# A change to a kernel

A Trainium2 kernel in raw Bass. Each change is traced through the code before it is run; then its result is given, and at the end why.

## The inputs

From the reference program:

~~~python
kernel_name = 'mk_prb_d2_jaxref_r8_78e25d'
~~~

The reference program's inputs, by name, type and shape:

~~~text
L0_attn_x: float32 [8, 256, 256]
L0_attn_Wq: float32 [256, 256]
L0_attn_Wk: float32 [256, 256]
L0_attn_Wv: float32 [256, 256]
L0_attn_Wo: float32 [256, 256]
L0_ffn_gate_w: float32 [8, 256]
L0_ffn_shared_wg: float32 [352, 256]
L0_ffn_shared_wu: float32 [352, 256]
L0_ffn_shared_wd: float32 [256, 352]
L0_ffn_exp_wg: float32 [8, 176, 256]
L0_ffn_exp_wu: float32 [8, 176, 256]
L0_ffn_exp_wd: float32 [8, 256, 176]
L1_attn_W_d_q: float32 [85, 256]
L1_attn_b_d_q: float32 [85]
L1_attn_q_norm_g: float32 [85]
L1_attn_q_norm_b: float32 [85]
L1_attn_W_u_q: float32 [256, 85]
L1_attn_b_u_q: float32 [256]
L1_attn_W_d_kv: float32 [136, 256]
L1_attn_b_d_kv: float32 [136]
L1_attn_kv_norm_g: float32 [128]
L1_attn_kv_norm_b: float32 [128]
L1_attn_W_u_kv: float32 [384, 128]
L1_attn_b_u_kv: float32 [384]
L1_attn_W_o: float32 [256, 256]
L1_attn_b_o: float32 [256]
L1_ffn_gate_W_packed: int32 [2048, 128]
L1_ffn_gate_scales: float32 [2048, 8]
L1_ffn_up_W_packed: int32 [2048, 128]
L1_ffn_up_scales: float32 [2048, 8]
L1_ffn_down_W_packed: int32 [256, 1024]
L1_ffn_down_scales: float32 [256, 64]
~~~

## The kernel

This version passes the check below. Parts that the changes do not touch are left out, as marked.

~~~python
from contextlib import ExitStack
import concourse.bass as bass
from concourse import mybir
F32 = mybir.dt.float32
F32R = mybir.dt.float32r
BF16 = mybir.dt.bfloat16
F16 = mybir.dt.float16
I32 = mybir.dt.int32
U16 = mybir.dt.uint16
U32 = mybir.dt.uint32
ALU = mybir.AluOpType
ACT = mybir.ActivationFunctionType
AX = mybir.AxisListType
P = 128
D = 256
KD = D // P
BATCHES, SEQ = 8, 256
TOKENS = BATCHES * SEQ
NT = 512
G = TOKENS // NT
EPS = 1e-5
E_FF, N_EXP, SH_FF = 176, 8, 352
T0 = 3
ST_M = [128, 128, SH_FF - 256]
SU_W = SH_FF + N_EXP
HALVES, HG = 2, 2
# ... lines 27 to 32 stand in the diff
ROUTE_SCALE = 2.5
DENOM = float(D) ** 0.5 / SEQ
MLP = 2048
T1 = MLP // P
# ... lines 37 to 48 left out
O_QKV = 3 * KD * D
# ... lines 50 to 55 left out
PIECES0 = [(0, 896), (896, O_SD), (O_SD, O_E)] + [(O_E + e * E_COLS, O_E + (e + 1) * E_COLS) for e in range(N_EXP)]
R_MASK = P
R_DESC = R_MASK + N_EXP * TT
R_START = R_DESC + N_EXP
# ... lines 60 to 68 stand in the diff
A_O = A_UKV + 2 * D
WA_COLS = A_O + KD * D
NS = 4
STAGE = E_COLS
EARLY, TURN_W = 13, 15
# ... lines 74 to 82 stand in the diff
                       mask_c, route_c, q4, s4, x1s, w4s, xs0, xs1, ys0, ys1, out):
    ctx = ExitStack()
    with ctx:
        def sb(name, shape, dt, where=ctx):
            return where.enter_context(nc.sbuf_tensor(name, shape, dt))
        def sem(name):
            return ctx.enter_context(nc.semaphore(name))
# ... lines 90 to 92 left out
        tok = sb("tok", [P, 3, 4, D], F32, ct)
        lgt0 = sb("lgt0", [P, NT], F32, ct)
        ct.close()
        ah = sb("ah", [P, WA_COLS], F32R)
        al = sb("al", [P, WA_COLS], F32R)
# ... lines 98 to 103 left out
        w_at = sb("w_at", [1, HALVES, 24], I32)
# ... lines 105 to 118 left out
        xh = sb("xh", [P, KD, NT], F32R)
        xl = sb("xl", [P, KD, NT], F32R)
# ... lines 121 to 129 left out
        c0 = ExitStack()
        cl = ExitStack()
        late = sb("late", [P, 2 * O_QKV], F32, cl)
# ... lines 133 to 149 stand in the diff
        mvx = sb("mvx", [P, G, 4, 2], F32, c0)
        sdx = sb("sdx", [P, G + 1, 4], F32, c0)
        rsx = sb("rsx", [P, G, 4], F32, c0)
        pick = sb("pick", [P, 2, N_EXP * TT], F32, c0)
# ... lines 154 to 157 left out
        xn = sb("xn", [P, 4, D], F32, c0)
        lgt1 = sb("lgt1", [P, NT], F32, c0)
        cv = ExitStack()
        hth = sb("hth", [P, 2, D], F32R, cv)
# ... lines 162 to 167 stand in the diff
        c0.close()
# ... lines 169 to 210 left out
        ring = [ctx.enter_context(nc.psum_tensor(f"ring{i}", [P, NT], F32)) for i in range(4)]
# ... lines 212 to 218 left out
        s_stage = [sem(f"weights_in{i}") for i in range(NS)]
        s_whi = sem("weights_hi")
        s_wlo = [sem(f"weights_split{i}") for i in range(2)]
# ... lines 222 to 226 left out
        s_rstd, s_xn, s_xh, s_xl = map(sem, ("inverse_deviation", "normed", "normed_hi", "normed_split"))
# ... lines 228 to 231 left out
        s_lgt, s_lg, s_sig, s_rt, s_pfx = map(sem, ("logit_rows", "logits", "scores", "route_steps", "counts"))
# ... lines 233 to 235 left out
        s_egu, s_sil, s_eh, s_eth, s_hth, s_htl, s_ey, s_yo = map(
# ... lines 237 to 239 left out
        s_gat = [sem(f"rows_back{i}") for i in range(4)]
# ... lines 241 to 245 left out
        s_words = [sem(f'words_in{i}') for i in range(2)]
# ... lines 247 to 253 stand in the diff
                  "latents_normed", "latents_turned", "latents_affine", "latents_hi", "latents_split"))
        s_qkv, s_vb, s_turnw, s_spread = map(sem, ("qkv", "v_biased", "rotary_in_weights", "spread_ready"))
# ... lines 256 to 328 left out
        half = O_QKV // 2
# ... lines 330 to 335 left out
        def staged(n):
            if n < EARLY:
                return stage[:, n % NS, 0:pieces[n][0].shape[1]]
# ... lines 339 to 356 stand in the diff
            def tokens_in(g):
                sp.dma_start(token_rows(g), xtok[:, 4 * g:4 * g + 4, :]).then_inc(s_tok[g], 16)
            def piece(n):
                if NS <= n < EARLY:
                    sp.wait_ge(s_wlo[n % 2], lo_of[n % 2].index(n - NS) + 1)
                sp.dma_start(staged(n), pieces[n][0]).then_inc(s_stage[n % NS], 16)
            def x_in(n):
                src = xT[:, :, n * NT:(n + 1) * NT] if n < G else x1_at(n - G)
                sp.dma_start(xg(n), src).then_inc(s_x[n % 2], 16)
# ... lines 366 to 370 left out
            def codes_in(n):
                if n >= 2:
                    sp.wait_ge(s_bits, 4 * (n - 1))
                sp.dma_start(words[:, n % 2, :], q4[:, n, :]).then_inc(s_words[n % 2], 16)
            def scales_in(n):
                if n >= 2:
                    sp.wait_ge(s_w4, 4 * (n - 1))
                sp.dma_start(scl[:, n % 2, :], s4[:, n, :]).then_inc(s_scl[n % 2], 16)
# ... lines 379 to 390 stand in the diff
                h = pp // PAIRS
# ... lines 392 to 407 left out
            def small_in():
                sp.dma_start(bc[:, :], biasc.partition_broadcast(P)).then_inc(s_bc, 16)
                for t, src in ((bv[:, :], biasv.partition_broadcast(P)), (gb[:, :], cols), (bout[:, :], bo), (spreadf[:, :], spread_c), (ident[:, :], identb_c.bitcast(BF16)),
                               (maskq[:, :], mask_c[0].bitcast(BF16)), (maskk[:, :], mask_c[1].bitcast(BF16))):
                    sp.dma_start(t, src).then_inc(s_const, 16)
# ... lines 413 to 424 left out
            for t, src in ((ones, ones_c), (rc, route_c)):
                sp.dma_start(t[:, :], src).then_inc(s_const, 16)
# ... lines 427 to 436 left out
            for i in range(2):
                sp.wait_ge(s_wlo[i], len([n for n in lo_of[i] if n < EARLY]))
            for n in range(2):
# ... lines 440 to 458 stand in the diff
                turned = turned_in(q)
                if turned is not None and turned + 2 < HALVES * PAIRS:
# ... lines 461 to 468 stand in the diff
                    x1_out(3)
                if q == 4:
                    sp.wait_ge(s_out, 16 * G)
# ... lines 472 to 498 stand in the diff
                    rows = slice(8 * m, 8 * m + 8)
                    def q_slots(part):
# ... lines 501 to 519 left out
            for n in range(G, 2 * G + 1):
# ... lines 521 to 525 left out
                        x_in(n + 1)
# ... lines 527 to 534 stand in the diff
            def prod(o, lo_hi_w, x_hi, x_lo, first, last):
                w_hi, w_lo = lo_hi_w
                pe.matmul(o, w_hi, x_hi, start=first, stop=False, skip_group_check=True)
                pe.matmul(o, w_lo, x_hi, start=False, stop=False, skip_group_check=True)
                return pe.matmul(o, w_hi, x_lo, start=False, stop=last, skip_group_check=True)
            def ln_mean(n):
                m = n - G
                pe.wait_ge(s_cadd, 4 * (m + 1))
                if n > G:
                    pe.wait_ge(s_vb, 2 * m)
# ... lines 545 to 552 left out
            def normed(n):
                pe.wait_ge(s_xl, n - G + 1)
                pe.wait_ge(s_xh, n - G + 1)
            def back(c):
                pe.wait_ge(s_cw, 2 * (c + 1))
                if c == 0:
                    pe.wait_ge(s_rt, ROUTE_STEPS * HALVES)
# ... lines 560 to 564 left out
            def down(tile_no, col, rows, last, first=False):
                pe.wait_ge(s_hl, tile_no + 1)
                th, tl = h_parts(tile_no)
                for m in range(KD):
                    s = slice(col + m * P, col + (m + 1) * P)
                    mm = prod(acc[:, m, :], (wh[0:rows, s], wl[0:rows, s]), th[0:rows, :], tl[0:rows, :],
                              first, last)
                mm.then_inc(s_dn, 1)
# ... lines 573 to 591 left out
            def counts(h):
                pe.wait_ge(s_rt, ROUTE_STEPS * h + 12)
                if h == 0:
                    pe.wait_ge(s_const, 32)
                n = N_EXP * TT
                pe.matmul(count_bank(h)[:, 0:n], rc[:, 0:P], rt[:, 4, :], start=True, stop=True, skip_group_check=True)
                pe.matmul(count_bank(h)[:, n:2 * n], ones[:, :], rt[:, 4, :], start=True, stop=True,
                          skip_group_check=True).then_inc(s_pfx, 1)
            def qkv(g, m, j):
                which, bank, done = ((2, (0, 3), s_v), (1, (1, 0), s_k), (0, (2, 1), s_q))[j]
# ... lines 602 to 642 left out
            def turn_rows(pp):
# ... lines 644 to 646 left out
                else:
                    pe.wait_ge(s_h, T0 * G)
                for t in range(pair_tiles(pp)):
                    for k in range(KD):
                        mm = pe.transpose(ring[2][:, t * D + k * P:t * D + (k + 1) * P],
# ... lines 652 to 658 stand in the diff
                pe.wait_ge(s_xtl, pp + 1)
# ... lines 660 to 662 left out
                for k in range(KD):
                    tok = slice(t * D + k * P, t * D + (k + 1) * P)
# ... lines 665 to 680 left out
            def expert_out(q, at):
# ... lines 682 to 686 left out
                for c in range(2):
                    tok = slice(c * P, (c + 1) * P)
                    gi, go = hth[0:E_CH, q % 2, tok], htl[0:E_CH, q % 2, tok]
                    cols = bass.ds(at + (O_E + 4 * E_FF + c * D), D)
                    pe.matmul(o, gi, wh[0:E_CH, cols], start=c == 0, stop=False, skip_group_check=True)
# ... lines 692 to 697 stand in the diff
            pe.wait_ge(s_wlo[1], 1)
            qkv(0, 0, 0)
# ... lines 700 to 711 stand in the diff
                shared(g, 0)
# ... lines 713 to 717 left out
                if g == 0:
                    pe.wait_ge(s_wlo[0], 3)
# ... lines 720 to 723 left out
                else:
                    for i in range(2):
                        pe.wait_ge(s_wlo[i], len([n for n in lo_of[i] if n < EARLY]))
# ... lines 727 to 731 left out
            for q in range(HALVES * TILES):
                expert_in(q, at[q])
                if q + 1 < HALVES * TILES:
                    if q + 1 == TILES:
                        pe.wait_ge(s_rt, ROUTE_STEPS * HALVES)
# ... lines 737 to 754 left out
                    ln_var(G)
# ... lines 756 to 779 stand in the diff
                    pe.transpose(ring[2][0:D_QR, t * P:(t + 1) * P], cn[:, t, 0:D_QR], identf[:, :])
                    mm = pe.transpose(ring[2][:, SEQ + t * P:SEQ + (t + 1) * P], cn[:, t, D_QR:], identf[:, :])
# ... lines 782 to 789 left out
            def up_k(nb):
# ... lines 791 to 793 left out
                for m in range(KD):
                    s = slice(A_UKV + m * P, A_UKV + (m + 1) * P)
                    o = ring[2][:, m * SEQ:(m + 1) * SEQ]
                    for part in (cth, ctl):
                        pe.matmul(o, spread[0:D_QR, :], part[0:D_QR, 0, :], start=part is cth, stop=False,
                                  skip_group_check=True)
# ... lines 800 to 811 left out
            def scores(nb, *fills):
                for j in fills:
# ... lines 814 to 827 left out
                    for n, h in enumerate(heads):
                        o = ring[j % 2][:, n * width:(n + 1) * width]
                        pe.matmul(o, qT[0:SLOT, h, i * P:(i + 1) * P], kT[0:SLOT, h, 0:width], start=True, stop=False,
                                  skip_group_check=True)
                        mm = pe.matmul(o[:, i * P:(i + 1) * P], ident[:, :], maskq[:, :], start=False, stop=True,
                                       skip_group_check=True)
# ... lines 834 to 841 left out
            def probs(nb, *fills):
                for f in fills:
# ... lines 844 to 853 left out
                    for n, h in enumerate(heads):
# ... lines 855 to 857 left out
                        mm = pe.matmul(o[:, 0:P], ident[:, :], maskk[:, :], start=False, stop=True,
                                       skip_group_check=True)
                    mm.then_inc(s_sT, 1)
            def values(nb, hg):
# ... lines 862 to 872 left out
                for i in range(2):
                    for hn in range(4):
                        o = bank[:, (4 * i + hn) * 51:(4 * i + hn + 1) * 51]
                        for kt in range(i + 1):
# ... lines 877 to 881 left out
                            pe.matmul(o, ph[:, slot, col:col + P], vv, start=kt == 0, stop=False,
                                      skip_group_check=True)
                            mm = pe.matmul(o, pl[:, slot, col:col + P], vv, start=False, stop=kt == i,
                                           skip_group_check=True)
# ... lines 886 to 893 left out
            def project(nb):
                g, hb = nb // 2, nb % 2
                pe.wait_ge(s_yl, nb + 1)
                for m in range(KD):
                    for k in range(KD):
                        s = w0k(A_O, D, k, m * P, (m + 1) * P)
                        mm = prod(acc[:, m, hb * SEQ:(hb + 1) * SEQ], (ah[:, s], al[:, s]), yh[:, k, :],
                                  yl[:, k, :], False, False)
                mm.then_inc(s_ao, 1)
# ... lines 903 to 909 stand in the diff
            for g in range(G):
# ... lines 911 to 920 stand in the diff
                    half1(g, t, 0).then_inc(s_gate, 1)
                def up1(t):
                    n = T0 * G + g * T1 + t
                    pe.wait_ge(s_h, n)
                    half1(g, t, 1).then_inc(s_gu, 1)
# ... lines 926 to 935 stand in the diff
                gate1(1)
# ... lines 937 to 1043 left out
        def _(a):
# ... lines 1045 to 1054 left out
            def weights(*which):
                for n in which:
                    a.wait_ge(s_stage[n % NS], 16 * (n // NS + 1))
                    if n == TURNED:
                        a.wait_ge(s_turnw, 3)
                    a.activation(pieces[n][1], staged(n), ACT.Copy).then_inc(s_whi, 1)
            def scales_hi(n):
                a.wait_ge(s_scl[n % 2], 16 * (n // 2 + 1))
                a.activation(scl_h[:, n % 2, :], scl[:, n % 2, :], ACT.Copy, scale=F4_UNIT).then_inc(s_sclh, 1)
# ... lines 1064 to 1068 left out
            def split_h(n, rows):
                a.wait_ge(s_h, n + 1)
                if n >= 3:
                    a.wait_ge(s_dn, h_before(n) + 1)
                if n < T0 * G and n % T0 == 1:
                    a.wait_ge(s_oproj, n // T0 + 1)
                a.activation(h_parts(n)[0][0:rows, :], hf[0:rows, n % 2, :], ACT.Copy).then_inc(s_hh, 1)
# ... lines 1076 to 1112 left out
            def gated_hi(q):
# ... lines 1114 to 1116 left out
                if q >= 2:
                    a.wait_ge(s_ey, q - 1)
                a.activation(hth[0:E_CH, q % 2, :], turned_bank(q), ACT.Copy).then_inc(
                    s_hth, 1)
            def expert_rows(pp):
                n = pair_tiles(pp)
                a.wait_ge(s_ey, TILES * (pp // PAIRS) + 2 * (pp % PAIRS) + n)
# ... lines 1124 to 1134 left out
            for g in range(G):
# ... lines 1136 to 1139 left out
                if g == 0:
# ... lines 1141 to 1148 stand in the diff
                        logit_rows(g)
                    activate(n, ring[gate_bank(t)], ST_M[t], ACT.Silu)
# ... lines 1151 to 1165 left out
            for q in range(HALVES * TILES):
# ... lines 1167 to 1169 left out
                if q >= 1:
# ... lines 1171 to 1180 stand in the diff
                    weights(14)
                if q == TILES + 15:
# ... lines 1183 to 1189 stand in the diff
            gated_hi(HALVES * TILES - 1)
            expert_rows(HALVES * PAIRS - 2)
            expert_rows(HALVES * PAIRS - 1)
            for done in s_yd:
                a.wait_ge(done, 16 * PAIRS)
# ... lines 1195 to 1207 left out
            def q_first(nb):
# ... lines 1209 to 1211 left out
                else:
                    for done in s_slot:
                        a.wait_ge(done, SLOTS * nb)
# ... lines 1215 to 1232 left out
            def place_max(nb):
                a.wait_ge(s_mtr, nb + 1)
                a.activation(mT[0:2 * H, :], ring[3][:, :].bitcast(BF16)[0:2 * H, 0:SEQ], ACT.Copy).then_inc(s_mT, 1)
# ... lines 1236 to 1257 left out
            for g in range(G):
# ... lines 1259 to 1264 left out
                        exponentials(nb, f)
# ... lines 1266 to 1273 stand in the diff
                hi(0)
# ... lines 1275 to 1297 left out
                gelu(7)
# ... lines 1299 to 1304 stand in the diff
                gelu(8)
# ... lines 1306 to 1338 left out
        def _(pool):
            def low(dst, src, hi):
                return pool.tensor_tensor(dst, src, hi.bitcast(F32), ALU.subtract)
            def split_h(n, rows):
                pool.wait_ge(s_hh, n + 1)
                th, tl = h_parts(n)
                low(tl[0:rows, :], hf[0:rows, n % 2, :], th[0:rows, :]).then_inc(s_hl, 1)
            def weights(*which):
                for n in which:
                    pool.wait_ge(s_whi, n + 1)
                    low(pieces[n][2], staged(n), pieces[n][1]).then_inc(s_wlo[1], 1)
            def w4_parts(k):
                n = k // 2
                pool.wait_ge(s_code, k + 1)
                pool.wait_ge(s_scll, n + 1)
                if k >= 2:
                    pool.wait_ge(s_w4out[k % 2], 32 * n)
                w = code[:, k % 2, :].bitcast(F16)
                pool.tensor_tensor(w4h[:, k % 2, :], w, scl_h[:, n % 2, :], ALU.mult).then_inc(s_w4, 1)
                pool.tensor_tensor(w4l[:, k % 2, :], w, scl[:, n % 2, :], ALU.mult).then_inc(s_w4, 1)
            def rows_out_to(h, *tiles):
                pool.wait_ge(s_rt, ROUTE_STEPS * h + 28)
                pool.wait_ge(s_fill[h], 16)
                for i in tiles:
                    for a in range(2):
                        pool.indirect_dma_start(xs_d[h][:, :], bass.IndirectOffsetOnAxis(ap=slot[:, h, a, i:i + 1], axis=0),
                                                tokens(HG * h + i // 4, i % 4), None).then_inc(s_disp[h], 16)
            def rows_back(c):
                h, i = c // TT, c % TT
                if c in (0, 4):
                    for done in s_yd:
                        pool.wait_ge(done, 16 * PAIRS // 2 * (1 if c == 0 else HALVES))
                if c == 0:
                    for done in s_fill:
                        pool.wait_ge(done, 16)
                elif c < 3:
                    pool.wait_ge(s_dn, T0 * G)
                elif c == 3:
                    pool.wait_ge(s_disp[1], 16 * 2 * TT)
                else:
                    pool.wait_ge(s_cbt, c // 4 * 4)
                    if c >= 8:
                        pool.wait_ge(s_plp, 16 * (c // 4 - 1))
                        pool.wait_ge(s_pld, 8 * (c // 4 - 1))
                for a in range(2):
                    pool.indirect_dma_start(back_rows(c)[:, a, :], None, ys_d[h][:, :],
                                            bass.IndirectOffsetOnAxis(ap=slot[:, h, a, i:i + 1], axis=0)).then_inc(
                        s_gat[c % 4], 16)
# ... lines 1387 to 1390 left out
            split_h(1, ST_M[1])
            split_h(2, ST_M[2])
            weights(7, 9)
# ... lines 1394 to 1433 stand in the diff
            pool.wait_ge(s_prep, SETUP0 + 2)
            pool.memset(kT[SLOT:SLOT + 2, :, :], 1.0).then_inc(s_prep, 1)
            pool.wait_ge(s_prep, SETUP0 + SETUP1)
            def split_values(nb):
                if nb:
                    pool.wait_ge(s_y, 4 * nb)
                pool.wait_ge(s_vb, nb + 1)
# ... lines 1441 to 1449 left out
            for g in range(G):
# ... lines 1451 to 1462 left out
                for t in range(4):
                    if t == 3:
                        split_values(b0)
                    split_h(n0 + t, P)
                    for c in more[t:t + 1]:
                        rows_back(c)
# ... lines 1469 to 1474 stand in the diff
                split_h(n0 + 8, P)
                probs_lo(b0, 9, 10)
                split_h(n0 + 9, P)
# ... lines 1478 to 1487 left out
        def _(v):
            def sub(dst, src, hi):
                return v.tensor_tensor(dst, src, hi.bitcast(F32), ALU.subtract)
            def ln_centre(n):
                v.wait_ge(s_cadd, 4 * (n - G + 1))
                v.wait_ge(s_mean, n - G + 1)
                if n == G:
                    v.wait_ge(s_gu, T0 * G)
                mean = ln_bank(n).unsqueeze(1).to_broadcast([P, KD, NT])
                v.tensor_tensor(xc[:, :, :], xg(n), mean, ALU.subtract).then_inc(s_xc, 1)
            def ln_inverse(n, *quarters):
                for i in quarters:
                    v.wait_ge(s_std, n - G + 1)
                    cols = slice(i * P, (i + 1) * P)
                    v.reciprocal(std_of(n)[:, cols], std_of(n)[:, cols]).then_inc(s_rstd, 1)
# ... lines 1503 to 1506 left out
            def ln_lo(n):
                v.wait_ge(s_xh, n - G + 1)
                sub(xl[:, :, :], xc[:, :, :], xh[:, :, :]).then_inc(s_xl, 1)
            def weights(*which):
                for n in which:
                    v.wait_ge(s_whi, n + 1)
                    sub(pieces[n][2], staged(n), pieces[n][1]).then_inc(s_wlo[0], 1)
# ... lines 1514 to 1573 left out
            def offsets(h):
                r, n = ROUTE_STEPS * h, N_EXP * TT
                tot, incl = rt[:, 5, :], rt[:, 6, :]
                size, base, end = filled[:, 0, :], filled[:, 1, :], filled[:, 2, :]
                v.wait_ge(s_pfx, h + 1)
                v.tensor_scalar(tot, count_bank(h)[:, n:2 * n], float(D), None, ALU.mult).then_inc(s_rt, 1)
                v.wait_ge(s_rt, r + 16)
                v.tensor_tensor_scan(incl, rc[:, R_MASK:R_MASK + n], tot, 0.0, ALU.mult, ALU.add).then_inc(s_rt, 1)
                v.wait_ge(s_rt, r + 17)
                v.tensor_scalar(size, ei(incl)[:, :, TT - 1], ROUND, None, ALU.add).then_inc(s_rt, 1)
                v.wait_ge(s_rt, r + 18)
                v.tensor_scalar(size.bitcast(U32), size.bitcast(U32), 0xFFFFFFFF - (P - 1), None,
                                ALU.bitwise_and).then_inc(s_rt, 1)
                v.wait_ge(s_rt, r + 19)
                v.tensor_scalar(base, size, float(2 ** 23), None, ALU.subtract).then_inc(s_rt, 1)
                v.wait_ge(s_rt, r + 20)
                v.tensor_tensor_scan(end, unit[:, :].to_broadcast([P, N_EXP]), base, 0.0, ALU.mult,
                                     ALU.add).then_inc(s_rt, 1)
                v.wait_ge(s_rt, r + 21)
                v.tensor_tensor(base, end, base, ALU.subtract).then_inc(s_rt, 1)
# ... lines 1594 to 1656 left out
            def weigh_rows(c):
                h, i = c // TT, c % TT
                rows = back_rows(c)
                v.wait_ge(s_gat[c % 4], 32 * (c // 4 + 1))
                v.tensor_scalar(rows[:, 0, :], rows[:, 0, :], share[:, h, 0, i:i + 1], None, ALU.mult).then_inc(s_cw, 1)
                v.wait_ge(s_cw, 2 * c + 1)
                v.scalar_tensor_tensor(out=rows[:, 1, :], in0=rows[:, 1, :], scalar=share[:, h, 1, i:i + 1],
                                       in1=rows[:, 0, :], op0=ALU.mult, op1=ALU.add).then_inc(s_cw, 1)
# ... lines 1665 to 1680 left out
            def code_bits(k):
# ... lines 1682 to 1690 left out
                if j == 0:
                    v.wait_ge(s_sclh, n + 1)
                    v.scalar_tensor_tensor(out=scl[:, n % 2, :], in0=scl[:, n % 2, :], scalar=F4_UNIT,
                                           in1=scl_h[:, n % 2, :], op0=ALU.mult, op1=ALU.subtract).then_inc(s_scll, 1)
            def code_join(k):
                j = k % 2
                v.wait_ge(s_bits, 2 * k + 2)
                if k >= 2:
                    v.wait_ge(s_w4, 2 * (k - 1))
                v.tensor_tensor(code[:, j, :], mag[:, :], sign[:, :], ALU.bitwise_or).then_inc(s_code, 1)
            def gated(n, bank, rows):
                v.wait_ge(s_act, n + 1)
                if n % T0 == 0:
                    v.wait_ge(s_vhl, 2 * (n // T0) + 2)
# ... lines 1705 to 1710 left out
            def codes(k):
                code_bits(k)
                code_join(k)
# ... lines 1714 to 1719 left out
            weights(2)
            v.wait_ge(s_prep, SETUP0)
            for g in range(G):
# ... lines 1723 to 1740 stand in the diff
                        token_stats(2)
# ... lines 1742 to 1747 left out
                    if g == 1 and t == 0:
                        weights(8)
# ... lines 1750 to 1769 stand in the diff
            residual(G - 1)
            for q in range(HALVES * TILES):
# ... lines 1772 to 1790 left out
                if q in W4_AT:
                    code_bits(W4_AT[q])
                if q == TILES + 3:
# ... lines 1794 to 1801 stand in the diff
                if q == TILES + 13:
                    add_rows(2)
# ... lines 1804 to 1821 stand in the diff
                v.wait_ge(s_gu, n + 1)
                v.tensor_tensor(hf[:, n % 2, :], hf[:, n % 2, :], pv[:, :], ALU.mult).then_inc(s_h, 1)
            def bias_latents(nb):
                v.wait_ge(s_cps, nb + 1)
# ... lines 1826 to 1853 left out
            tiles = lambda bank: bank[:, :].rearrange("p (t n) -> p t n", t=2)
# ... lines 1855 to 1930 left out
            for g in range(G):
                b0, b1 = 2 * g, 2 * g + 1
                tile1 = lambda t: gated1(T0 * G + g * T1 + t)
                if g == 0:
                    bias_latents(0)
                    latent_stats(0)
                    latent_spread(0)
# ... lines 1938 to 1943 stand in the diff
                q_third(b0)
# ... lines 1945 to 1980 left out
                q_third(b1)
# ... lines 1982 to 1987 stand in the diff
                probs_hi(b0, 1)
# ... lines 1989 to 2040 left out
                for j in range(KD):
                    last = v.scalar_tensor_tensor(out=xg(g)[:, j, :], in0=acc[:, j, :], scalar=bout[:, j:j + 1],
                                                  in1=xg(g)[:, j, :], op0=ALU.add, op1=ALU.add)
                last.then_inc(s_res, 1)
def _layouts(i):
# ... lines 2046 to 2051 left out
    def tiles(w, n):
# ... lines 2053 to 2056 left out
    def expert(e):
        gate_up = rows2(np.concatenate([a["L0_ffn_exp_wg"][e].T, a["L0_ffn_exp_wu"][e].T], 1))
        down = np.zeros((P, 2, D), f)
# ... lines 2060 to 2097 left out
    for i, r in enumerate((a["L1_attn_b_u_q"], a["L1_attn_b_u_q"][other], cos, sin)):
        cols[:, C_BQ + KD * i:C_BQ + KD * (i + 1)] = r[order_q].reshape(KD, P).T
# ... lines 2100 to 2111 stand in the diff
    masks[1][np.tril_indices(P, -1)] = MASKED
    route_c = np.zeros((P, R_COLS), f)
# ... lines 2114 to 2125 left out
def kernel(**inputs):
# ... lines 2127 to 2131 left out
    for name, a in _layouts(inputs).items():
        a = np.ascontiguousarray(a)
        arrays[name] = a
        args[name] = nc.dram_tensor(name, a.shape, mybir.dt.from_np(a.dtype), kind="ExternalInput").ap()
    args["out"] = nc.dram_tensor("out", (P, KD, TOKENS), F32, kind="ExternalOutput").ap()
    args["x1s"] = nc.dram_tensor("x1s", (P, KD, TOKENS), F32, kind="Internal").ap()
    for name in ("xs0", "xs1", "ys0", "ys1"):
        args[name] = nc.dram_tensor(name, (ROWS, D), F32, kind="Internal").ap()
    args["w4s"] = nc.dram_tensor("w4s", (2, P, 3 * KD * MLP), F32, kind="Internal").ap()
# ... lines 2141 to 2144 left out
~~~

## The check

Each version is built for the chip and then run in the instruction-level simulator with its race detector on. The run must end, and the outputs must be finite and agree with the reference within bounds. A version can fail by a data race, a semaphore race, a deadlock, NaN or inf, wrong values, a read of memory that it has not written, or a refusal by the build. The simulator fills memory that was never written with NaN and refuses most reads of bytes that still belong to an earlier tile.

## Change 1, to the kernel above

~~~diff
--- before.py
+++ after.py
@@ -27,6 +27,7 @@
 TT = HG * NT // P
 TILES = 23
 PAIRS = (TILES + 1) // 2
+LOWEST = [0] * 8 + [1] * 8 + [2] * 2 + [3, 4, 5, 6, 7]
 ROWS = TILES * P
 E_CH = E_FF // 2
 E_COLS = 2 * 2 * E_FF + 2 * D
@@ -60,9 +61,8 @@
 R_COLS = R_START + 24
 ROUTE_STEPS = 31
 ROUND = float(2 ** 23 + P - 1)
-O_F4 = 0
-F4 = 2 * KD * P
-W4_TILE = F4 + D
+W4_BLOCK = 6 * 512
+BLOCKS = 4
 A_DN = 0
 A_UQ = A_DN + KD * 256
 A_UKV = A_UQ + D
@@ -74,9 +74,8 @@
 QW = 512
 NQ = 3 * MLP // QW
 F4_UNIT = 2.0 ** 14
-W4_AT = {4: 6, 9: 7, 13: 8, 17: 9, 19: 10, 21: 11, 23: 12, 25: 13, 27: 14, 30: 15, 33: 16, 35: 17, 37: 18, 39: 19,
-         41: 20, 43: 21, 44: 22, 45: 23}
-W4_CUTS = [(0, 3), (3, 5), (5, 8), (8, 12), (12, T1)]
+W4_AT = {1: 4, 4: 5, 8: 6, 10: 7, 14: 8, 17: 9, 19: 10, 21: 11, 23: 12, 25: 13, 27: 14, 29: 15, 31: 16, 33: 17, 35: 18,
+         36: 19, 37: 20, 38: 21, 39: 22, 40: 23}
 NP = 6
 NE = 4
 def transformer_blocks(nc, xT, xtok, w0, wa, turn_w, biasc, biasv, cols, spread_c, bo, ones_c, ident_c, identb_c,
@@ -133,17 +132,6 @@
         cl.close()
         wqh = sb("wqh", [P, O_QKV], F32R, c0)
         wql = sb("wql", [P, O_QKV], F32R, c0)
-        cs = ExitStack()
-        stage = sb("stage", [P, NS, STAGE], F32, cs)
-        cs.close()
-        words = sb("words", [P, 2, QW], I32, c0)
-        mag = sb("mag", [P, QW], U16, c0)
-        sign = sb("sign", [P, QW], U16, c0)
-        code = sb("code", [P, 2, QW], U16, c0)
-        scl = sb("scl", [P, 2, QW], F32, c0)
-        scl_h = sb("scl_h", [P, 2, QW], BF16, c0)
-        w4h = sb("w4h", [P, 2, QW], F32R, c0)
-        w4l = sb("w4l", [P, 2, QW], F32R, c0)
         unit = sb("unit", [P, 1], F32, c0)
         rc = sb("rc", [P, R_COLS], F32, c0)
         bx = sb("bx", [P, 4, 6], F32, c0)
@@ -162,6 +150,17 @@
         htl = sb("htl", [P, 2, D], F32R, cv)
         cv.close()
         vs = sb("vs", [P, 2, NT], F32, c0)
+        cs = ExitStack()
+        stage = sb("stage", [P, NS, STAGE], F32, cs)
+        cs.close()
+        words = sb("words", [P, 2, QW], I32, c0)
+        mag = sb("mag", [P, QW], U16, c0)
+        sign = sb("sign", [P, QW], U16, c0)
+        scl = sb("scl", [P, 2, QW], F32, c0)
+        code = sb("code", [P, 2, QW], U16, c0)
+        scl_h = sb("scl_h", [P, 2, QW], BF16, c0)
+        w4h = sb("w4h", [P, 2, QW], F32R, c0)
+        w4l = sb("w4l", [P, 2, QW], F32R, c0)
         vhh, vhl = hh, hl
         vfl = hf
         kvt = vs
@@ -247,7 +246,7 @@
         s_scl = [sem(f"scales_in{i}") for i in range(2)]
         s_bits, s_sclh, s_scll, s_code, s_w4 = map(
             sem, ("bit_steps", "scales_hi", "scales_split", "codes", "w4_parts"))
-        s_w4out, s_w4in = [sem(f"w4_stored{i}") for i in range(2)], [sem(f"w4_in{i}") for i in range(len(W4_CUTS))]
+        s_w4out, s_w4in = [sem(f"w4_stored{i}") for i in range(2)], [sem(f"w4_in{i}") for i in range(BLOCKS)]
         s_gate = sem("gate_ready")
         s_cps, s_c, s_bn, s_cstd, s_crs, s_cn, s_ctr, s_ct, s_cth, s_ctl = map(
             sem, ("latents", "latents_biased", "latent_stats", "latent_deviation", "latent_inverse",
@@ -339,18 +338,13 @@
             half = WA_COLS // 2
             return (late[:, 8 * D:8 * D + half], xc[:, :, :].rearrange("p k t -> p (k t)")[:, 0:half],
                     sq[:, :, :].rearrange("p k t -> p (k t)")[:, 0:3 * D])[n - EARLY]
-        lo_of = {0: list(range(0, TURN_W, 2)), 1: list(range(1, TURN_W, 2))}
+        lo_of = {0: [0, 2, 4, 6, 8, 10, 14], 1: [1, 3, 5, 7, 9, 11, 12, 13]}
         def w0k(off, width, k, a, b):
             return slice(off + k * width + a, off + k * width + b)
-        def w4_at(dst, n, j):
-            c = n % 6
-            tiled = dst.rearrange("p (t c) -> p t c", t=T1)
-            if c < 4:
-                q = 2 * (n // 6) + c // 2
-                tiles = tiled[:, :, 0:F4].rearrange("p t (b d) -> p t b d", d=P)
-                return tiles[:, 4 * q:4 * q + 4, KD * (c % 2) + j, :]
-            q = 2 * (n // 6) + c - 4
-            return tiled[:, 4 * q + j:4 * q + 4:2, F4:W4_TILE]
+        def gate_up_at(t, half, k):
+            return t // 4 * W4_BLOCK + (KD * half + k) * QW + t % 4 * P
+        def down_at(t):
+            return t // 4 * W4_BLOCK + (2 * KD + t % 2) * QW + t % 4 // 2 * D
         block = ctx.enter_context(nc.Block())
         @block.sync
         def _(sp):
@@ -379,12 +373,14 @@
             def w4_out(k):
                 sp.wait_ge(s_w4, 2 * (k + 1))
                 for i, src in enumerate((w4h, w4l)):
-                    sp.dma_start(w4_at(w4s[i], k // 2, k % 2), src[:, k % 2, :].bitcast(F32)).then_inc(s_w4out[k % 2], 16)
+                    sp.dma_start(w4s[i][:, k * QW:(k + 1) * QW], src[:, k % 2, :].bitcast(F32)).then_inc(s_w4out[k % 2], 16)
                 if k % 2 and k // 2 + 2 < NQ:
                     codes_in(k // 2 + 2)
                     scales_in(k // 2 + 2)
             def w4_load(c):
-                a, b = (t * W4_TILE for t in W4_CUTS[c])
+                for done in s_w4out:
+                    sp.wait_ge(done, 32 * 3 * (c + 1))
+                a, b = c * W4_BLOCK, (c + 1) * W4_BLOCK
                 for i, dst in enumerate((wh, wl)):
                     sp.dma_start(dst[:, a:b].bitcast(F32), w4s[i][:, a:b]).then_inc(s_w4in[c], 16)
             def rows_load(pp):
@@ -440,19 +436,18 @@
                 codes_in(n)
                 scales_in(n)
             x1_out(1)
-            w4_out(0)
-            w4_out(1)
             sp.wait_ge(s_out, 16 * 2)
             x_in(3)
             clear(1)
-            w4_out(2)
+            w4_out(0)
             x1_out(2)
             sp.wait_ge(s_out, 16 * 3)
             x_in(4)
-            w4_out(3)
+            w4_out(1)
             rows_load(0)
             rows_load(1)
-            w4_out(4)
+            w4_out(2)
+            w4_out(3)
             for q in range(HALVES * TILES):
                 if q == 0:
                     rows_load(2)
@@ -461,8 +456,6 @@
                     rows_load(turned + 2)
                 if q >= 3 and pair_done(q - 3) is not None:
                     rows_store(pair_done(q - 3))
-                if q == 1:
-                    w4_out(5)
                 if q - 3 in W4_AT:
                     w4_out(W4_AT[q - 3])
                 if q == 2:
@@ -472,27 +465,20 @@
                     x_in(5)
                 if q == 6:
                     small_in()
-                if q == TILES + 1:
+                if q == TILES + 11:
                     sp.wait_ge(s_oproj, G)
                     sp.wait_ge(s_dn, T0 * G)
-                    for i in range(2):
-                        sp.wait_ge(s_w4out[i], 32 * 5)
+                    sp.wait_ge(s_ey, TILES + N_EXP)
                     w4_load(0)
-                if q == TILES + 13:
-                    sp.wait_ge(s_ey, TILES + N_EXP)
-                    for i in range(2):
-                        sp.wait_ge(s_w4out[i], 32 * 6)
+                if q == TILES + 21:
+                    sp.wait_ge(s_ey, TILES + 18)
                     w4_load(1)
                 if q == TILES:
                     for n in range(EARLY, TURN_W + 1):
                         piece(n)
             rows_store(HALVES * PAIRS - 2)
             rows_store(HALVES * PAIRS - 1)
-            sp.wait_ge(s_ey, HALVES * TILES)
-            for k in range(21, 2 * NQ):
-                w4_out(k)
-            for i in range(2):
-                sp.wait_ge(s_w4out[i], 32 * NQ)
+            sp.wait_ge(s_ey, TILES + 21)
             w4_load(2)
             def place(nb):
                 for m in range(KD):
@@ -527,8 +513,8 @@
                 if n < 2 * G:
                     place(2 * (n - G))
                     if n == G:
+                        sp.wait_ge(s_ey, HALVES * TILES)
                         w4_load(3)
-                        w4_load(4)
                     place(2 * (n - G) + 1)
         @block.tensor
         def _(pe):
@@ -652,7 +638,7 @@
                                           rows_in[:, 2 * (pp % 2) + t, k * P:(k + 1) * P], identf[:, :])
                 mm.then_inc(s_tx, 1)
             def expert_at(q):
-                return pe.value_load(w_at[0:1, q // TILES, q % TILES:q % TILES + 1], min_val=E_COLS if q % TILES >= N_EXP else 0,
+                return pe.value_load(w_at[0:1, q // TILES, q % TILES:q % TILES + 1], min_val=LOWEST[q % TILES] * E_COLS,
                                      max_val=(N_EXP - 1) * E_COLS)
             def expert_in(q, at):
                 pp, t = pair_of(q), q % TILES % 2
@@ -692,6 +678,20 @@
                     pe.matmul(o, gi, wl[0:E_CH, cols], start=False, stop=False, skip_group_check=True)
                     mm = pe.matmul(o, go, wh[0:E_CH, cols], start=False, stop=c == 1, skip_group_check=True)
                 mm.then_inc(s_ey, 1)
+            def latents(nb):
+                g, hb = nb // 2, nb % 2
+                if hb:
+                    pe.wait_ge(s_vb, nb)
+                for t in range(2):
+                    tok = slice(hb * SEQ + t * P, hb * SEQ + (t + 1) * P)
+                    o = ring[2][:, t * 256:(t + 1) * 256]
+                    for k in range(KD):
+                        s = w0k(A_DN, 256, k, 0, 256)
+                        xx = (xh[:, k, tok], xl[:, k, tok])
+                        pe.matmul(o, xx[0], ah[:, s], start=k == 0, stop=False, skip_group_check=True)
+                        pe.matmul(o, xx[1], ah[:, s], start=False, stop=False, skip_group_check=True)
+                        mm = pe.matmul(o, xx[0], al[:, s], start=False, stop=k == KD - 1, skip_group_check=True)
+                mm.then_inc(s_cps, 1)
             pe.wait_ge(s_ident, 16)
             turn_tokens(0)
             pe.wait_ge(s_wlo[0], 1)
@@ -700,12 +700,12 @@
             for g in range(G):
                 qkv(g, 0, 1)
                 qkv(g, 0, 2)
-                if g == 2:
-                    counts(0)
                 if g < G - 1:
                     turn_tokens(g + 1)
                 for j in range(3):
                     qkv(g, 1, j)
+                if g == 2:
+                    counts(0)
                 if g == 0:
                     pe.wait_ge(s_wlo[0], 2)
                     pe.wait_ge(s_wlo[1], 2)
@@ -756,24 +756,12 @@
                 if q >= 2:
                     expert_out(q - 2, at[q - 2])
             turn_gated(HALVES * TILES - 1)
+            for i in range(2):
+                pe.wait_ge(s_wlo[i], len(lo_of[i]))
+            normed(G)
+            latents(0)
             for q in (HALVES * TILES - 2, HALVES * TILES - 1):
                 expert_out(q, at[q])
-            for i in range(2):
-                pe.wait_ge(s_wlo[i], len(lo_of[i]))
-            def latents(nb):
-                g, hb = nb // 2, nb % 2
-                if hb:
-                    pe.wait_ge(s_vb, nb)
-                for t in range(2):
-                    tok = slice(hb * SEQ + t * P, hb * SEQ + (t + 1) * P)
-                    o = ring[2][:, t * 256:(t + 1) * 256]
-                    for k in range(KD):
-                        s = w0k(A_DN, 256, k, 0, 256)
-                        xx = (xh[:, k, tok], xl[:, k, tok])
-                        pe.matmul(o, xx[0], ah[:, s], start=k == 0, stop=False, skip_group_check=True)
-                        pe.matmul(o, xx[1], ah[:, s], start=False, stop=False, skip_group_check=True)
-                        mm = pe.matmul(o, xx[0], al[:, s], start=False, stop=k == KD - 1, skip_group_check=True)
-                mm.then_inc(s_cps, 1)
             def turn_latents(nb):
                 pe.wait_ge(s_cn, 4 * (nb + 1))
                 for t in range(2):
@@ -903,7 +891,7 @@
             def half1(g, t, half):
                 bank = (pm, pv)[half]
                 for k in range(KD):
-                    c = t * W4_TILE + (KD * half + k) * P
+                    c = gate_up_at(t, half, k)
                     mm = prod(bank[:, :], (wh[:, c:c + P], wl[:, c:c + P]), xh[:, k, :], xl[:, k, :], k == 0,
                               k == KD - 1)
                 return mm
@@ -911,10 +899,8 @@
                 b0, b1 = 2 * g, 2 * g + 1
                 def gate1(t):
                     n = T0 * G + g * T1 + t
-                    if g == 0:
-                        for c, cut in enumerate(W4_CUTS):
-                            if t == cut[0]:
-                                pe.wait_ge(s_w4in[c], 32)
+                    if g == 0 and t % BLOCKS == 0:
+                        pe.wait_ge(s_w4in[t // BLOCKS], 32)
                     if g == 0 and t == 0:
                         pe.wait_ge(s_yo, HALVES * PAIRS)
                     pe.wait_ge(s_act, n)
@@ -926,10 +912,7 @@
                 def down1(t):
                     if t == 0:
                         pe.wait_ge(s_res, G + g)
-                    down(T0 * G + g * T1 + t, t * W4_TILE + F4, P, t == T1 - 1, t == 0)
-                if g == 0:
-                    normed(G)
-                    latents(0)
+                    down(T0 * G + g * T1 + t, down_at(t), P, t == T1 - 1, t == 0)
                 gate1(0)
                 up1(0)
                 turn_latents(b0)
@@ -1141,8 +1124,6 @@
                     weights(3, 4)
                 vhat_hi(g, 0)
                 vhat_hi(g, 1)
-                if g == 3:
-                    scales_hi(2)
                 for t in range(T0):
                     n = g * T0 + t
                     if t == T0 - 1:
@@ -1171,10 +1152,8 @@
                     gated_hi(q - 1)
                 if q == 0:
                     scores_of(1)
-                if q == 2:
-                    scales_hi(3)
-                if W4_AT.get(q + 2, 1) % 2 == 0 and q > 2:
-                    scales_hi(W4_AT[q + 2] // 2)
+                if W4_AT.get(q + 1, 1) % 2 == 0:
+                    scales_hi(W4_AT[q + 1] // 2)
                 if q == TILES + 2:
                     weights(13)
                 if q == TILES + 4:
@@ -1183,7 +1162,7 @@
                     ln_square(G)
                 if q == TILES + 17:
                     ln_std(G)
-                if q == TILES + 21:
+                if q == TILES + 20:
                     ln_hi(G)
                 if q >= 2 and pair_done(q - 2) is not None:
                     expert_rows(pair_done(q - 2))
@@ -1266,8 +1245,7 @@
                 if g == 0:
                     a.wait_ge(s_const, 16 * 9)
                     a.wait_ge(s_res, G)
-                    for done in s_w4out:
-                        a.wait_ge(done, 32 * NQ)
+                    a.wait_ge(s_w4, 4 * NQ)
                     a.activation(spread[:, :], spreadf[:, :], ACT.Copy).then_inc(s_spread, 1)
                     latents_std(b0)
                 gelu(0)
@@ -1299,6 +1277,9 @@
                 k_second(b1)
                 if g < G - 1:
                     a.wait_ge(s_cbt, 4 * g + 8)
+                if g == 0:
+                    for done in s_w4out:
+                        a.wait_ge(done, 32 * NQ)
                 probs_e(b0, 0, 1)
                 hi(7)
                 probs_e(b0, 2, 3, 4, 5)
@@ -1394,40 +1375,45 @@
             split_h(3, ST_M[0])
             split_h(4, ST_M[1])
             split_h(5, ST_M[2])
-            weights(11)
+            weights(11, 12)
+            rows_out_to(0, 0)
+            split_h(6, ST_M[0])
+            rows_out_to(0, 1)
+            split_h(7, ST_M[1])
+            rows_out_to(0, 2)
+            split_h(8, ST_M[2])
+            rows_out_to(0, 3, 4)
             w4_parts(0)
+            rows_out_to(0, 5, 6, 7)
+            split_h(9, ST_M[0])
             w4_parts(1)
-            rows_out_to(0, 0, 1)
-            split_h(6, ST_M[0])
-            rows_out_to(0, 2)
-            split_h(7, ST_M[1])
-            rows_out_to(0, 3)
-            split_h(8, ST_M[2])
+            split_h(10, ST_M[1])
             w4_parts(2)
-            rows_out_to(0, 4, 5)
+            split_h(11, ST_M[2])
             w4_parts(3)
-            split_h(9, ST_M[0])
-            rows_out_to(0, 6)
-            split_h(10, ST_M[1])
-            rows_out_to(0, 7)
-            split_h(11, ST_M[2])
-            for k in range(4, 7):
-                w4_parts(k)
-            rows_out_to(1, 0, 1, 2)
+            w4_parts(4)
+            w4_parts(5)
+            rows_out_to(1, 0, 1)
+            w4_parts(6)
+            rows_out_to(1, 2, 3)
             w4_parts(7)
-            rows_out_to(1, 3, 4, 5)
+            rows_out_to(1, 4, 5)
             w4_parts(8)
             rows_out_to(1, 6, 7)
             for k in range(9, 14):
                 w4_parts(k)
-            for c in range(4):
-                rows_back(c)
+            rows_back(0)
+            w4_parts(14)
+            rows_back(1)
+            w4_parts(15)
+            rows_back(2)
+            w4_parts(16)
+            rows_back(3)
             weights(13)
-            for k in range(14, 2 * NQ):
+            for k in range(17, 2 * NQ):
                 w4_parts(k)
             pool.wait_ge(s_res, G)
-            for i in range(2):
-                pool.wait_ge(s_w4out[i], 32 * NQ)
+            pool.wait_ge(s_ey, HALVES * TILES)
             pool.memset(v3[:, :, :, :, DH:], 0.0).then_inc(s_prep, 1)
             pool.wait_ge(s_prep, SETUP0 + 1)
             pool.memset(v3[:, :, :, 0, DH:], 1.0).then_inc(s_prep, 1)
@@ -1469,6 +1455,9 @@
                 for t in range(4, 6):
                     split_h(n0 + t, P)
                 split_h(n0 + 6, P)
+                if g == 0:
+                    for done in s_w4out:
+                        pool.wait_ge(done, 32 * NQ)
                 probs_lo(b0, 0, 1)
                 split_h(n0 + 7, P)
                 probs_lo(b0, 3, 4, 6, 7)
@@ -1723,18 +1712,17 @@
                 attention(g, 0)
                 if g < G - 1:
                     tokens_lo(g + 1)
-                if g == 2:
-                    offsets(0)
                 attention(g, 1)
                 vhat_lo(g, 0)
                 vhat_lo(g, 1)
                 if g == 0:
                     weights(4)
                 if g == 2:
+                    offsets(0)
                     positions(0)
                     owners(0)
                 if g == 3:
-                    codes(3)
+                    codes(2)
                 for t in range(T0):
                     gated(g * T0 + t, ring[gate_bank(t) + 1], ST_M[t])
                     if g == 0 and t == 0:
@@ -1750,20 +1738,15 @@
                     if g == 1 and t == 1:
                         weights(10)
                     if g == 1 and t == 2:
-                        weights(12)
                         choose(0, 0)
                         choose(0, 1)
                         shares(0)
-                    if g == 2 and t == 0:
+                    if g == 2 and t == 1:
                         codes(0)
-                    if g == 2 and t == 1:
+                    if g == 2 and t == 2:
                         codes(1)
-                    if g == 2 and t == 2:
-                        codes(2)
-                    if g == 3 and t == 0:
-                        codes(4)
                     if g == 3 and t == 1:
-                        codes(5)
+                        codes(3)
                 if g < G - 1:
                     residual(g)
             rows_lo(0)
@@ -1794,8 +1777,8 @@
                     turn_weights()
                 if q == TILES + 4:
                     weights(14)
-                if TILES + 7 <= q < TILES + 11:
-                    weigh_rows(q - TILES - 7)
+                if q - TILES in (7, 8, 10, 11):
+                    weigh_rows((7, 8, 10, 11).index(q - TILES))
                 if q == TILES + 10:
                     add_rows(0)
                     add_rows(1)
@@ -1804,18 +1787,15 @@
                     add_rows(3)
                 if q == TILES + 15:
                     ln_centre(G)
+                if q == TILES + 17:
+                    ln_inverse(G, 0, 1)
                 if q == TILES + 18:
-                    ln_inverse(G, 0, 1)
+                    ln_inverse(G, 2, 3)
                 if q == TILES + 19:
-                    ln_inverse(G, 2, 3)
-                if q == TILES + 20:
                     ln_scale(G)
-                if q == TILES + 22:
+                if q == TILES + 21:
                     ln_lo(G)
             gated_lo(HALVES * TILES - 1)
-            code_join(2 * NQ - 1)
-            for i in range(2):
-                v.wait_ge(s_w4out[i], 32 * NQ)
             v.wait_ge(s_res, G)
             def gated1(n):
                 v.wait_ge(s_act, n + 1)
@@ -1938,6 +1918,8 @@
                     turn_bias()
                 norm_latents(b0)
                 tile1(0)
+                if g == 0:
+                    v.wait_ge(s_w4, 4 * NQ)
                 latents_lo(b0)
                 tile1(1)
                 q_rest(b0)
@@ -1982,6 +1964,9 @@
                 k_rest(b1)
                 k_third(b1)
                 bias_v(b1)
+                if g == 0:
+                    for done in s_w4out:
+                        v.wait_ge(done, 32 * NQ)
                 probs_hi(b0, 0)
                 tile1(7)
                 probs_lo(b0, 0)
@@ -2100,12 +2085,11 @@
     order = np.array([2 * ((t // 2) * P + p) + t % 2 for t in range(T1) for p in range(P)])
     up = lambda w: w[order].T.reshape(P, 4, QW)
     down = a["L1_ffn_down_W_packed"].T[:, perm].reshape(8, P, D).transpose(1, 0, 2).reshape(P, 4, QW)
-    by_half = lambda g, u, d: np.concatenate([p for i in (0, 2) for p in (
-        g[:, i:i + 1], u[:, i:i + 1], g[:, i + 1:i + 2], u[:, i + 1:i + 2], d[:, i:i + 2])], 1)
-    q4 = by_half(up(a["L1_ffn_gate_W_packed"]), up(a["L1_ffn_up_W_packed"]), down)
+    by_block = lambda *kinds: np.concatenate([w[:, i:i + 1] for i in range(4) for w in kinds], 1)
+    q4 = by_block(up(a["L1_ffn_gate_W_packed"]), up(a["L1_ffn_up_W_packed"]), down)
     ups = lambda w: np.repeat(w[order].T, 16, 0).reshape(P, 4, QW)
     downs = np.repeat(a["L1_ffn_down_scales"].T[:, perm], 16, 0).reshape(8, P, D).transpose(1, 0, 2).reshape(P, 4, QW)
-    s4 = by_half(ups(a["L1_ffn_gate_scales"]), ups(a["L1_ffn_up_scales"]), downs)
+    s4 = by_block(ups(a["L1_ffn_gate_scales"]), ups(a["L1_ffn_up_scales"]), downs)
     bf16 = lambda c: (c.view(np.uint32) >> 16).astype(np.uint16)
     masks = np.zeros((2, P, P), f)
     masks[0][np.triu_indices(P, 1)] = MASKED
~~~

### Trace

1. Hunks in order.
 - Adds `LOWEST`; replaces the F4/W4_TILE layout with `W4_BLOCK` = 3072 columns and `BLOCKS` = 4; rewrites `W4_AT`.
 - Moves `stage` and the words/mag/sign/scl/code/scl_h/w4h/w4l group behind `vs`.
 - Resizes `s_w4in` to 4. Moves piece 12 from `s_wlo[0]` to `s_wlo[1]`.
 - SP: linear `w4_out` stores, a new wait in `w4_load`, moved stores and loads.
 - PE: tighter `min_val`, `counts(0)` later, `latents(0)` before the last `expert_out`, new weight columns.
 - ACT: `scales_hi(2)` and `scales_hi(3)` placed by `W4_AT[q + 1]`; `ln_hi` one trip earlier; the final `s_w4out` wait later.
 - Pool and Vector: reordered `w4_parts`, `rows_out_to`, `rows_back`, `codes`, weigh and LN steps, and the overlay waits. Host: `by_block`.

2. Layout. Gate, up and down each give chunk i, so group n = 3*block + kind and k = 6*block + 2*kind + j. `gate_up_at(5, 1, 0)` = 3072 + 2*512 + 128: block 1, up, k slot 0, tile 1. `down_at(t)` starts at slot 4 + t % 2, and (t % 4 // 2)*256 stays inside 512 columns. For t = 15 it is 9216 + 5*512 + 256 = 12032, and 256 more ends at 12288 = 4*3072. In bounds and consistent with the host order.

3. Space. The moved group holds 4096+1024+1024+4096+2048+2048+4096+4096 = 22528 bytes, and `stage` 4*1216*4 = 19456, so `stage` still lies under the group. Its total is unchanged. The layer-1 overlays are in lines left out, so their exact overlap cannot be judged.

4. Piece 12. Pool runs `weights(11, 12)` and increments `s_wlo[1]`; Vector's `weights(12)` is gone. The counts below EARLY become 6 and 7, matching the lists. For piece 12, `lo_of[0].index(8) + 1` = 5 covers Vector's pieces 0, 2, 4, 6, 8. Closed.

5. Can `w4_load` read rows not yet stored? Block c holds three k of each parity, 32 increments each, hence `32 * 3 * (c + 1)`. Could a later k of that parity fill the count early? `w4_parts(k)` waits `s_w4out[k % 2], 32 * n` before rewriting its slot, and `w4_out(k)` waits for those parts, so one k per parity is in flight. The Trainium skill warns about DMAs that share a semaphore; here the full earlier count stands before the next pair is issued.

6. Early codes. `codes(2)` at g = 3 joins after `s_w4` >= 2, which is `w4_parts(0)` behind `split_h(8)`. `codes(3)` after `gated(10)` needs `s_w4` >= 4, `w4_parts(1)` behind `split_h(9)`. Neither depends on a later Vector step. `w4_parts(2)` needs `w4_out(0)`, issued after `clear(1)`. No cycle there.

7. Rows back. `weigh_rows(1)` at q = 31 needs `rows_back(1)` behind `w4_parts(14)`, whose code bits are made at 27. `weigh_rows(3)` at q = 34 needs `w4_parts(16)`, code bits at 31, `scales_hi(8)` at ACT q = 30 and store 14 at SP q = 30. All are earlier steps. Holds.

8. Scales. `scales_hi(n)` runs on ACT at q with W4_AT[q+1] = 2n and waits `s_scl[n % 2], 16 * (n // 2 + 1)`. In the loop, `scales_in(n)` is issued only at the end of `w4_out(2n - 3)`, at SP trip key + 3:
 - n = 4: `w4_out(5)` at SP 7; ACT at 13.
 - n = 7: `w4_out(11)` at SP 24; ACT at 26.
 - n = 9: `w4_out(15)` at SP 32; ACT at 34.
 - n = 10: `w4_out(17)` at SP 36; ACT at 36.
 - n = 11: `w4_out(19)`, key 36, at SP 39; key 39 holds 22, so ACT at 38.
 For the last, ACT trip 38 depends on SP trip 39.

9. Does SP trip 39 reach `w4_out(19)` without ACT trip 38? Its order is the turned `rows_load`, then `rows_store(pair_done(q - 3))`, then `if q - 3 in W4_AT: w4_out(...)`. Here q - 3 = 36. With TILES = 23, 36 % 23 = 13, an odd tile. Pairs are tiles 2j and 2j+1 (`t = q % TILES % 2`, `2 * (pp % PAIRS) + n` in the `s_ey` wait). So tile 13 ends pair 6 of half 1, pair 18. The body of `pair_done` is left out, but the tails confirm it: both SP and ACT finish pairs 22 and 23 after the loop, as this reading requires.

10. Who makes pair 18's rows? ACT's `expert_rows(pair_done(q - 2))`, at q - 2 = 36, therefore ACT q = 38. In that trip the new `scales_hi(W4_AT[q + 1] // 2)` stands above `expert_rows`. It waits for `s_scl[1]` >= 16*6 = 96. Groups 1, 3, 5, 7, 9 give 80; the last 16 come from `scales_in(11)`.

11. Could another line issue `scales_in(11)`? The early loop issues 0 and 1; every other comes from `k // 2 + 2` with odd k, and 11 needs k = 19. That call appears only through `W4_AT` at SP trip 39, below the store. The wait inside `rows_store` is left out, but it has to follow the copy by `expert_rows` that fills its source. Thus ACT waits for scales 11, SP waits for pair 18's rows, and neither moves.

12. The old schedule, tested the same way: group 11 came from `w4_out(19)` at SP 42, and ACT asked for it at 42 through `q + 2`. SP trip 42 had `pair_done(39)`, tile 16, which ends no pair; the prior store needed ACT at 40. So no cycle stood there, and the new one comes from the consecutive keys 35 to 40.

13. Remaining places. `ln_inverse` at q = 40 follows ACT's `ln_std` at 40; `ln_lo` at 44 follows `ln_hi` at 43. `latents(0)` waits for both `s_wlo` counts and `normed(G)`. The `LOWEST` bounds affect asserted ranges only: eight experts fill 23 tiles, and tile 22 at least 7 is plausible with padded empties. The overlay waits remain partly unverified.

14. Weighing: the cycle of steps 8 to 11 depends on program order and counts, so timing cannot avoid it, and the run would stop before layer 1 and its overlays. The remaining doubt is the unprinted wait in `rows_store`. The forecast is a deadlock between SP trip 39 and ACT trip 38.

Verdict before the run: it deadlocks (chance of passing: 10 in 100).

### Result

The version deadlocked.

~~~text
DeadlockException: Deadlock detected!
simulate(): machine quiescent with 15 timeline(s) still parked — deadlock:
  Core 0: ACT waits for SP, SP waits for ACT.
  Core 0: ACT is stuck at I-8760 (Activation, kernel.py:1046): scales_in1 (Sem186) is 80 and must be >= 96. SP I-315 (DMACopy, kernel.py:372) would add 16, but comes 4 instructions after I-308, where SP is stuck.
  Core 0: SP is stuck at I-308 (DMACopy, kernel.py:399): expert_rows (Sem165) is 18 and must be >= 19. ACT I-8765 (Activation, kernel.py:1110) would add 1, but comes 3 instructions after I-8760, where ACT is stuck; 5 more instructions would add to it.
  Core 0: DVE is stuck at I-11526 (EventSemaphore, just before kernel.py:1640): expert_activated (Sem159) is 39 and must be >= 40. ACT I-8768 (Activation, kernel.py:1095) would add 1, but comes 5 instructions after I-8760, where ACT is stuck; 6 more instructions would add to it.
  Core 0: PE is stuck at I-3680 (Matmult, kernel.py:537): squares (Sem129) is 0 and must be >= 1. ACT I-8762 (Activation, kernel.py:1030) would add 1, but comes 1 instruction after I-8760, where ACT is stuck; 3 more instructions would add to it.
  Core 0: PL is stuck at I-10257 (Even
~~~

## Trying a fix

Steps 8 to 11 found it: ACT's `scales_hi(11)` has `scales_in1` at 80 of 96, SP's store has `expert_rows` at 18 of 19. Publishing those rows must precede the scale wait, so `scales_hi` moves behind `expert_rows`. The message is cut at PL.

~~~diff
--- before.py
+++ after.py
@@ -1153,6 +1153,4 @@
                 if q == 0:
                     scores_of(1)
-                if W4_AT.get(q + 1, 1) % 2 == 0:
-                    scales_hi(W4_AT[q + 1] // 2)
                 if q == TILES + 2:
                     weights(13)
@@ -1167,4 +1165,6 @@
                 if q >= 2 and pair_done(q - 2) is not None:
                     expert_rows(pair_done(q - 2))
+                if W4_AT.get(q + 1, 1) % 2 == 0:
+                    scales_hi(W4_AT[q + 1] // 2)
             gated_hi(HALVES * TILES - 1)
             expert_rows(HALVES * PAIRS - 2)
~~~

At ACT trip 38 the squares and pair 18's rows now come first, so SP can store them, issue `w4_out(19)` and supply `scales_in(11)`. `code_bits(22)` needs those scales only at Vector trip 39. No count or space changes. The other keys depend on earlier stores. A second fault could still sit in the moved overlays or early `latents(0)`, whose left-out neighbours cannot be checked; that is the main doubt. Chance of passing: 77 in 100.

The patched version passed the check.

The run confirms that the reordered trip ends with agreeing outputs; the patched version was not run on a chip. This is a cure: the rows that SP must store no longer stand behind a wait that SP feeds, and `W4_AT` and the earlier loads stay. Given up is the chance to convert scales ahead of `expert_rows` in a shared trip. No other printed `W4_AT` key needs mending. The overlay waits and `latents(0)` passed together, so none is proven alone.

## Why change 1 failed

The rule comes from the code and the message: each engine meets its waits in program order, so a request must not stand ahead of work on which its own supply depends. The passing kernel kept to this by its keys 39 and 44: SP supplied group 11 at trip 42, ACT asked at 42 through `q + 2`, and SP's last store before that needed ACT trip 40.

A chip would likely hang too (not run): the waits are unsatisfiable, a cause that the Trainium skill's page "Debugging Trainium Hangs" names.

The trace in hindsight. Steps 8 to 11 decided it, and they hold. Step 9 inferred the body of `pair_done`, and step 11 the wait in `rows_store`, whose lines are left out; the message settles both for pair 18. PE's wait for `squares`, which ACT would add one instruction after its own stop, fits q = 38 = `TILES + 15`. Step 14 is wrong in one detail, that the run would stop before layer 1 and its overlays: SP had passed `w4_load(0)` at trip 34, which loads layer 1's first weight block, and the wait for `squares` belongs to layer 1's first normalization. The failing run left open the layer-1 overlays of steps 3 and 13, since it stopped earlier; the patched version passed with that placement unchanged.

To carry over. When a schedule table drives several engines at different offsets, compute for every entry the trip where each resource is requested and the trip that supplies it, then list every wait placed ahead of the supply on its engine, in that trip and before it, and check that none depends, directly or through another engine, on work behind the request.
